# A change to a kernel

A Trainium2 kernel in raw Bass. Each change is traced through the code before it is run; then its result is given, and at the end why.

## The inputs

The reference program's inputs, by name, type and shape:

~~~text
x: float32 [8, 128, 512]
ctx_4096: float32 [8, 128, 512]
mask_BxSxS2_bk0: bool [8, 128, 128]
L0_attn_Wqkv: float32 [512, 384]
L0_attn_bqkv: float32 [384]
L0_attn_Wo: float32 [128, 512]
L0_attn_bo: float32 [512]
L0_xattn_position_bias: float32 [32, 128, 128]
L0_xattn_ln_weight: float32 [512]
L0_xattn_w_q: float32 [4096, 512]
L0_xattn_w_k: float32 [4096, 512]
L0_xattn_w_v: float32 [4096, 512]
L0_xattn_w_out: float32 [512, 4096]
L0_ffn_base_W: float32 [512, 512]
L0_ffn_router_W: float32 [8, 512]
L0_ffn_lora_A: float32 [8, 512, 16]
L0_ffn_lora_B: float32 [8, 16, 512]
~~~

## The kernel

This version passes the check below. Parts that the changes do not touch are left out, as marked.

~~~python
from contextlib import ExitStack
import concourse.bass as bass
from concourse import mybir
ALU = mybir.AluOpType
ACT = mybir.ActivationFunctionType
AX = mybir.AxisListType
F32 = mybir.dt.float32
F32R = mybir.dt.float32r
P = 128
B = 8
C = 512
KC = C // P
T = B * P
HEADS = 32
PAIR = 2
GROUPS = HEADS // PAIR
HALF = B // 2
BANK = 512
QUAD = 32
FFN_PARTS = 4
# ... lines 21 to 23 left out
QKV_COLS, OUT_COLS = slice(0, KC * 3 * P), slice(KC * 3 * P, KC * 3 * P + C)
# ... lines 25 to 28 left out
SLOTS = 7
A11_AT, S_C, S_D, A_LAST = slice(0, 1), slice(1, 3), slice(3, 5), slice(5, 7)
PIECE = PAIR * C
QKA, WV, WO, QKB = range(4)
Q_COLS, K_COLS = slice(0, C), slice(C, 2 * C)
LOOPED = 2 * (GROUPS - 2)
V1, V0, K0, Q0, K1 = range(LOOPED, LOOPED + 5)
FIRST = K1
# ... lines 37 to 40 left out
def decoder_kernel(nc, x, ctx_t, mask, w_qkv, b_qkv, w_o, b_o, ln_w, pos_bias, weights, w_base, w_routed, w_lora_b,
                   out):
    with ExitStack() as ctx:
# ... lines 44 to 48 left out
        def put(name, at, shape, dt=F32):
            return nc.alloc_sbuf_tensor_at(name, shape, dt, offset=at)
        def sb(name, shape, dt=F32):
# ... lines 52 to 54 left out
            return put(name, region(n), shape, dt)
        def sem(name):
            return ctx.enter_context(nc.semaphore(name))
        KB = 1024
        acc = sb("acc", [P, B, C])
        ctx_at, x_at = region(56 * KB), region(56 * KB)
        w_at, raw_at, st_at, rows_at, turn_at = (region(k * KB) for k in (28, 8, 16, 16, 8))
        tok_shape = [P, SLOTS, 2, BANK]
        tok_raw, tok = [], []
        for name, at in (("ctx", ctx_at), ("x", x_at)):
            tok.append([put(f"{name}_hi", at, tok_shape, F32R), put(f"{name}_lo", at + 28 * KB, tok_shape, F32R)])
            tok_raw.append(put(f"{name}_raw", at + 28 * KB, tok_shape))
        OF_CTX, OF_X = 0, 1
        w_shape = [P, SLOTS, 2 * P]
        w = [[put(f"w{p}_hi", w_at + 14 * KB * p, w_shape, F32R),
              put(f"w{p}_lo", w_at + 14 * KB * p + 7 * KB, w_shape, F32R)] for p in range(2)]
        w_sum = [put(f"w{p}_sum", w_at + 14 * KB * p + 7 * KB, w_shape) for p in range(2)]
        raw = [put(f"raw{p}", raw_at + 4 * KB * p, [P, 4, 2 * P]) for p in range(2)]
        last_raw = [t[:, :, :].rearrange("p (i j) n -> p i j n", i=PAIR)[:, :, 1, :] for t in raw]
        st = [put(f"st{p}", st_at + 8 * KB * p, [P, PAIR, 2, BANK]) for p in range(2)]
        turned = put("turned", turn_at, [P, PAIR, B, 4, QUAD])
        rows = put("rows", rows_at, [P, B, C])
        xt = [put("xt_hi", x_at, [P, KC, T], F32R), put("xt_lo", x_at + 16 * KB, [P, KC, T], F32R)]
        wq = [put("wq_hi", x_at + 32 * KB, [P, KC * 3 * P + C], F32R),
              put("wq_lo", x_at + 40 * KB, [P, KC * 3 * P + C], F32R)]
        ot0 = [put("ot0_hi", x_at + 48 * KB, [P, T], F32R), put("ot0_lo", x_at + 52 * KB, [P, T], F32R)]
        raw_a = put("raw_a", turn_at, [P, KC * 3 * P + C])
        qt0, kt0, vt0 = (put(n, rows_at + 4 * KB * i, [P, T]) for i, n in enumerate(("qt0", "kt0", "vt0")))
        probs0 = put("probs0", rows_at + 12 * KB, [P, B, P])
        probs0_t = put("probs0_t", turn_at + 2 * KB, [P, B, P])
        b_o_rows = put("b_o_rows", rows_at, [P, C])
        bias_mask = [put(f"bias_mask{j}", rows_at + 4 * KB * j, [P, B, P]) for j in range(PAIR)]
        mask_add = put("mask_add", rows_at + 8 * KB, [P, B, P])
        bias = put("bias", rows_at + 12 * KB, [P, PAIR, P])
        mask_raw = put("mask_raw", rows_at + 14 * KB, [P, B, P], mask.dtype)
# ... lines 90 to 95 stand in the diff
        by_block = [t[:, :, :].rearrange("p b n -> p (b n)").rearrange("p (c b q) -> p c b q", c=4, b=B)
                    for t in probs]
        weighed = [put("weighed0", w_at + 26 * KB, [P, HALF, P]), put("weighed1", rows_at + 14 * KB, [P, HALF, P])]
        ot = [put("ot_hi", ctx_at + 12 * KB, [P, PAIR, T], F32R), put("ot_lo", ctx_at + 20 * KB, [P, PAIR, T], F32R)]
        ffn_cols = KC * C + KC * ROUTED + C
        ffn = [put("ffn_hi", ctx_at + 28 * KB, [P, ffn_cols], F32R),
               put("ffn_lo", ctx_at + 42 * KB, [P, ffn_cols], F32R)]
        ffn_raw = put("ffn_raw", ctx_at + 42 * KB, [P, ffn_cols])
# ... lines 104 to 108 left out
        earlier = sb("earlier", [P, NE, NE])
# ... lines 110 to 132 left out
        base_s = [t[:, 0:KC * C].rearrange("p (c n) -> p c n", c=KC) for t in ffn]
        routed_s = [t[:, KC * C:KC * (C + ROUTED)].rearrange("p (c n) -> p c n", c=KC) for t in ffn]
        lora_b_s = [t[:, KC * (C + ROUTED):ffn_cols] for t in ffn]
        keys = nc.dram_tensor("keys", [GROUPS, P, PAIR * T], F32).ap()
        values = nc.dram_tensor("values", [GROUPS, QUAD, PAIR * B, 4, 4, QUAD], F32).ap()
        by_blocks = nc.dram_tensor("by_blocks", [PAIR, 4, QUAD, 4, B * QUAD], F32).ap()
        bank = [ctx.enter_context(nc.psum_tensor(f"bank{i}", [P, BANK], F32)) for i in range(8)]
        QK, SC, TO, VO = bank[0:2], bank[2:4], bank[4:6], bank[6:8]
# ... lines 141 to 143 left out
        LAST_OUT = (SC + QK + VO) + SC
# ... lines 145 to 147 left out
        raw_o_loaded = sem("raw_o_loaded")
        small_loaded = sem("small_loaded")
        b_o_loaded = sem("b_o_loaded")
        ctx_loaded = [sem(f"ctx_loaded{s}") for s in range(4)]
        raw_loaded = [sem(f"raw_loaded{p}") for p in range(2)]
        mask_loaded = sem("mask_loaded")
        bias_loaded = sem("bias_loaded")
# ... lines 155 to 161 stand in the diff
        stored = sem("stored")
        ident_ready = sem("ident_ready")
        const_step = sem("const_step")
        consts_ready = sem("consts_ready")
        stats_step = sem("stats_step")
        spread_step = sem("spread_step")
        spread_ready = sem("spread_ready")
# ... lines 169 to 196 left out
        product_done = sem("product_done")
# ... lines 198 to 203 left out
        wo_hi_ready = sem("wo_hi_ready")
        wo_lo_ready = sem("wo_lo_ready")
        scores_done = sem("scores_done")
# ... lines 207 to 212 left out
        probs_turned = sem("probs_turned")
        blocks_turned = sem("blocks_turned")
        probs_t0_copied = sem("probs_t0_copied")
        probs_t1_copied = sem("probs_t1_copied")
        pv_done = sem("pv_done")
        ot_hi_ready = sem("ot_hi_ready")
        ot_lo_ready = sem("ot_lo_ready")
        out_done = sem("out_done")
        out_added = sem("out_added")
# ... lines 222 to 237 left out
        def cols(i, n=P):
            return slice(n * i, n * (i + 1))
# ... lines 240 to 243 left out
        def _(sp):
# ... lines 245 to 249 left out
            def fetch_heads(p, g, part):
                for i in range(PAIR):
                    sp.dma_start(raw[p][:, 2 * i:2 * i + 2, :].rearrange("p j n -> p (j n)"),
                                 weights[g, (QKA, QKB)[i], :, part]).then_inc(raw_loaded[p], 16)
# ... lines 254 to 258 left out
            def fetch_out(g):
                for i in range(PAIR):
                    sp.dma_start(raw_o[:, cols(i, C)], weights[g, WO, :, cols(i, C)]).then_inc(raw_loaded[1], 16)
            def fetch_ctx(n, slot, k, j):
                sp.dma_start(tok_raw[OF_CTX][:, slot, :, :],
                             ctx_t[:, 2 * k:2 * k + 2, cols(j, BANK)]).then_inc(ctx_loaded[n], 16)
# ... lines 265 to 273 left out
            sp.wait_ge(scores_done, 2)
            sp.dma_start(b_o_rows[:, :], b_o.partition_broadcast(P)).then_inc(b_o_loaded, 16)
            def store_keys(k):
                sp.wait_ge(dve_took, 6 * k + 3)
                sp.wait_ge(act_took, 8 * k + 4)
                sp.dma_start(keys[k + 2], st[0][:, :, :, :].rearrange("p i j n -> p (i j n)")).then_inc(k_stored, 16)
# ... lines 280 to 285 left out
            def ahead(k, first=False):
                if not first:
# ... lines 288 to 294 left out
            ahead(0, first=True)
# ... lines 296 to 302 left out
            with sp.Fori(7, GROUPS - 4) as k:
# ... lines 304 to 313 left out
            store_values(GROUPS - 3, GROUPS - 1)
            sp.wait_ge(w_lo_ready[1], 2 * V0 + 2)
            fetch_heads(1, 0, Q_COLS)
            store_values(GROUPS - 2, 1)
            sp.wait_ge(w_lo_ready[0], 2 * K0 + 4)
            fetch_heads(0, 1, K_COLS)
# ... lines 320 to 327 stand in the diff
                                 values[g, :, :, a, :, :].rearrange("q b d n -> q b (d n)")).then_inc(v_loaded, 16)
            def fetch_bias(g):
                sp.wait_ge(bias_mask_ready, PAIR * g)
                sp.dma_start(bias[:, :, :], pos_bias[g]).then_inc(bias_loaded, 16)
            def store_blocks(g, j):
                sp.wait_ge(blocks_turned, 2 * (PAIR * g + j) + 2)
                sp.dma_start(by_blocks[j].rearrange("a k c n -> (a k) (c n)"),
                             by_block[j].rearrange("p c b q -> p (c b q)")).then_inc(blocks_stored[j], 16)
            def load_probs_t(g, j):
                sp.wait_ge(blocks_stored[j], 16 * g + 16)
                if not isinstance(g, int) or g:
                    sp.wait_ge(pv_done, 2 * PAIR * g + 2 * j)
                for c in range(4):
                    sp.dma_start(probs_t[j][cols(c, QUAD), :, :, :].rearrange("k a b q -> k a (b q)"),
                                 by_blocks[j, :, :, c, :].rearrange("a k n -> k a n")
                                 ).then_inc(probs_t_loaded[j], 16)
            def fetch_queries(g):
                sp.wait_ge(w_lo_ready[0], 4 * (Q_USE + g))
                fetch_heads(0, g, Q_COLS)
# ... lines 347 to 355 stand in the diff
            sp.wait_ge(w_lo_ready[0], 2 * K1 + 4)
            fetch_heads(0, 1, Q_COLS)
            store_blocks(0, 0)
# ... lines 359 to 366 stand in the diff
            def fetch_ffn():
                n = 0
                for src, width in ((w_base, KC * C), (w_routed, KC * ROUTED), (w_lora_b, C)):
# ... lines 370 to 384 stand in the diff
                if first:
                    fetch_ffn()
            refill(1, first=True)
            with sp.Fori(2, GROUPS - 2) as g:
                refill(g)
            refill(GROUPS - 2, ahead=1)
# ... lines 391 to 397 left out
        def _(pool):
# ... lines 399 to 428 left out
            def sum_weights(p, m, free=None, between=None):
                if free is not None:
                    pool.wait_ge(product_done, free[0])
# ... lines 432 to 439 left out
                if free is not None:
                    pool.wait_ge(product_done, free[1])
# ... lines 442 to 444 left out
            def sum_for(n):
                sum_weights(n % 2, n // 2, (SLOTS * (n - 1),) * 2)
            def sum_for_queries(g, between=None):
                done = SLOTS * (FIRST + g - 1)
                sum_weights(0, Q_USE + g, (done + 3, done + 5), between)
            def add_mask(g, j):
                pool.wait_ge(bias_loaded, 16 * (g + 1))
                if not isinstance(g, int) or g:
                    pool.wait_ge(scores_biased, 2 * (PAIR * g + j))
# ... lines 454 to 463 stand in the diff
            root(0, half(1), spans(0, 1))
            sum_weights(0, 0)
            pool.wait_ge(w_o_hi_ready, 1)
            pool.tensor_tensor(wq[1][:, OUT_COLS], raw_a[:, OUT_COLS], wq[0][:, OUT_COLS].bitcast(F32),
                               ALU.subtract).then_inc(w_o_lo_ready, 1)
            sum_weights(1, 0)
# ... lines 470 to 479 left out
            with pool.Fori(11, GROUPS - 2) as k:
                sum_weights(0, k, (SLOTS * (2 * k - 1),) * 2)
                sum_weights(1, k, (SLOTS * 2 * k,) * 2)
            for n in (V1, V0, K0, Q0, K1):
                sum_for(n)
            def normalise_probs(g, j, last=False):
                for i in range(2):
                    pool.wait_ge(scale_ready, 2 * (PAIR * g + j) + i + 1)
                    s = PAIR * g + j
                    if last and j:
                        pool.wait_ge(probs_turned, 2 + i + 1)
                    elif not isinstance(s, int) or s:
                        pool.wait_ge(blocks_turned, 2 * s - 1 + i)
                    pool.tensor_tensor(weighed[i][:, :, :], probs[j][:, half(i), :],
                                       row_scale[:, j, half(i)].unsqueeze(2).to_broadcast([P, HALF, P]),
# ... lines 495 to 502 stand in the diff
                at = cols(i, ffn_cols // FFN_PARTS)
                pool.tensor_tensor(ffn[1][:, at], ffn_raw[:, at], ffn[0][:, at].bitcast(F32),
                                   ALU.subtract).then_inc(ffn_lo_ready, 1)
            def pair(g, then=None, last=False):
                if not last:
                    sum_for_queries(g + 1)
# ... lines 509 to 522 stand in the diff
            root(2, half(1), spans(2, 1))
        @block.tensor
        def _(pe):
            def three_pass(out_ap, pairs, start=True, stop=True, again=False):
                n = len(pairs) * 3
                k = 0
                for lhs, rhs in pairs:
                    for a, b in ((0, 0), (0, 1), (1, 0)):
                        ins = pe.matmul(out_ap, lhs[a], rhs[b], start=start and k == 0, stop=stop and k == n - 1,
                                        skip_group_check=again)
                        k += 1
                return ins
            def turn_rows(layer, i):
                if i == 0 and layer:
                    pe.wait_ge(out_added, (0, B, B * (GROUPS + 1) - HALF)[layer])
# ... lines 538 to 558 left out
            def follow_rows(out_ap, lhs, i):
                for c in range(KC):
                    pe.wait_ge(xt_lo_ready, KC * i + c + 1)
                    ins = three_pass(out_ap, [(lhs(c), [s[:, c, cols(i, BANK)] for s in xt])],
                                     start=(c == 0), stop=(c == KC - 1))
                return ins
            def project_qkv(i, parts=(0, 1, 2)):
                for part in parts:
                    n = 3 * i + part
                    if n >= 2:
                        pe.wait_ge(qkv_copied, n - 1)
                    follow_rows(QK[n % 2][:, :], lambda c: [s[:, c, cols(part)] for s in w_qkv_s],
# ... lines 571 to 576 left out
            def scores(i, q, k):
                for t in range(HALF):
                    ins = pe.matmul(SC[i][:, cols(t)], q(HALF * i + t), k(HALF * i + t), start=True, stop=True)
                ins.then_inc(scores_done, 1)
            def own_scores(i):
                scores(i, lambda b: qt0[:, cols(b)], lambda b: kt0[:, cols(b)])
            def turn_probs(s, of, halves=(0, 1)):
                for i in halves:
# ... lines 585 to 588 left out
            def weigh_values(s, values_of, turned_probs, halves=(0, 1)):
                for i in halves:
                    pe.wait_ge((probs_t0_copied, probs_t1_copied)[i], s + 1)
# ... lines 592 to 598 left out
            def own_out(i):
                pe.wait_ge(ot_lo_ready, i + 1)
                pe.wait_ge(w_o_lo_ready, 1)
                for b in range(HALF * i, HALF * (i + 1)):
                    if i:
                        pe.wait_ge(out_added, b - HALF + 1)
                    elif b == len(SC):
                        pe.wait_ge(values_copied, 2)
                    three_pass(OWN_OUT[b][:, :], [([s[:, cols(b)] for s in ot0], w_o_s)]).then_inc(out_done, 1)
            def project(n, p, m, of, slots=range(SLOTS), odd=False, same=False, follow=None):
                y, other = (QK[1], QK[0]) if odd else (QK[0], QK[1])
                for s in slots:
# ... lines 611 to 624 left out
                    to = (y, other, y, other, y, other, y)[s]
                    three_pass(to[:, :],
                               [([h[:, s, cols(k)] for h in w[p]], [h[:, s, k, :] for h in tok[of]])
                                for k in range(2)], start=s in (0, 1, 5), again=True).then_inc(product_done, 1)
            def project_ctx(n, slots=range(SLOTS), **kw):
                project(n, n % 2, n // 2, OF_CTX, slots, odd=n % 2 == 1, **kw)
            def head_scores(g, j):
                s = PAIR * g + j + 1
                if j == 0 and (not isinstance(g, int) or g):
                    pe.wait_ge(out_added, B * g - 2)
# ... lines 635 to 641 stand in the diff
                    pe.wait_ge(probs_t_loaded[j], 64 * g + 64)
# ... lines 643 to 649 stand in the diff
                        b = HALF * i + t
                        ins = pe.matmul(TO[i][:, cols(t)], v[:, j, b, :], probs_t[j][:, :, b, :], start=True, stop=True)
                    ins.then_inc(pv_done, 1)
            def turn_last_probs(j):
                for i in range(2):
                    pe.wait_ge(probs_ready, 2 * (HEADS - 1 + j) + i + 1)
                    for t in range(HALF):
                        ins = pe.transpose(QK[i][:, cols(t)], weighed[i][:, t, :], ident[:, :])
                    ins.then_inc(probs_turned, 1)
            def project_out(g, some=range(B)):
                pe.wait_ge(wo_lo_ready, g + 1)
                for b in some:
                    if b == 0:
                        pe.wait_ge(ot_lo_ready, 2 + 2 * PAIR * g + 3)
                        pe.wait_ge(out_added, B * (g + 1))
                    elif b == 2:
                        pe.wait_ge(ot_lo_ready, 2 + 2 * PAIR * g + 4)
                    elif b == 4:
                        pe.wait_ge(scores_biased, 2 + 2 * PAIR * (g + 2))
                    elif b >= 6:
                        pe.wait_ge(out_added, B * (g + 1) + b - 5)
                    three_pass(OUT[b][:, :],
                               [([s[:, j, cols(b)] for s in ot], [s[:, j, :] for s in wo])
                                for j in range(PAIR)]).then_inc(out_done, 1)
# ... lines 674 to 706 left out
            with pe.Fori(7, GROUPS - 2) as k:
# ... lines 708 to 711 left out
            def project_queries(g, slots):
                project(FIRST + g, 0, Q_USE + g, OF_X, slots, same=True)
            pe.wait_ge(x_lo_ready, SLOTS)
# ... lines 715 to 718 left out
            project_ctx(K1, (0, 1))
            head_scores(0, 1)
            project_ctx(K1, range(2, SLOTS))
            def pair(g, first=False, last=False):
                project_queries(g, range(4))
                weigh_head_values(g - 1, 0)
# ... lines 725 to 733 stand in the diff
                    project_out(g - 1, range(6))
                    turn_last_probs(0)
                    project_out(g - 1, (6, 7))
                else:
                    project_out(g - 1)
            pair(1, first=True)
            with pe.Fori(2, GROUPS - 1) as g:
                pair(g)
            pair(GROUPS - 1, last=True)
# ... lines 743 to 749 stand in the diff
                pe.wait_ge(wo_lo_ready, GROUPS)
                pe.wait_ge(out_added, B * g + 6)
                pe.wait_ge(scores_biased, 2 * HEADS + 2)
                pe.wait_ge(ot_lo_ready, 2 * HEADS)
                part(0, 0)
                part(1, 0)
# ... lines 756 to 770 stand in the diff
                for pair_of in range(2):
                    for c in range(KC):
                        if pair_of == 0:
                            pe.wait_ge(xt_lo_ready, 2 * KC + KC * i + c + 1)
                        for n in range(2):
                            ins = three_pass(VO[n][:, slice(ROUTED_AT * pair_of, ROUTED_AT * pair_of + ROUTED)],
# ... lines 777 to 779 left out
            def base_out(i, some):
                for t in some:
# ... lines 782 to 786 left out
                    three_pass(BASE[t][:, :],
# ... lines 788 to 794 left out
            def lora(i):
                pe.wait_ge(mid_lo_ready, i + 1)
                for t in range(HALF):
                    b = HALF * i + t
                    three_pass(BASE[t][:, :], [([s[:, 0, cols(b)] for s in ot], lora_b_s)],
                               start=False).then_inc(ffn_done, 1)
            turn_rows(2, 0)
            pe.wait_ge(ffn_lo_ready, FFN_PARTS)
            pe.wait_ge(out_added, B * (GROUPS + 1))
# ... lines 804 to 815 left out
        def _(act):
            def split_rows(layer, i):
                for c in range(KC):
                    act.wait_ge(rows_t_done, 2 * KC * layer + KC * i + c + 1)
                    act.activation(xt[0][:, c, cols(i, BANK)], ROWS_T[layer][c][:, :], ACT.Copy,
# ... lines 821 to 827 left out
            def normalise(layer, i, some, last=True):
# ... lines 829 to 832 left out
                if last:
# ... lines 834 to 841 left out
            def copy_probs_t(s, to):
                act.wait_ge(probs_turned, 2 * s + 1)
                act.copy(to[:, half(0), :], tiles(TO[0])).then_inc(probs_t0_copied, 1)
            def split_out(s, to, halves=(0, 1)):
                for i in halves:
                    act.wait_ge(pv_done, 2 * s + i + 1)
                    act.copy(to(i), TO[i][:, :]).then_inc(ot_hi_ready, 1)
            def split_head_out(g, j):
                split_out(PAIR * g + j + 1, lambda i: ot[0][:, j, cols(i, BANK)])
            def copy_qkv(i, part):
                act.wait_ge(qkv_done, 3 * i + part + 1)
                act.activation((qt0, kt0, vt0)[part][:, cols(i, BANK)], QK[(3 * i + part) % 2][:, :], ACT.Identity,
                               bias=b_qkv_cols[:, part:part + 1]).then_inc(qkv_copied, 1)
            def ctx_high(slot):
# ... lines 856 to 860 left out
                act.copy(tok[OF_CTX][0][:, slot, :, :], tok_raw[OF_CTX][:, slot, :, :]).then_inc(ctx_hi_ready, 1)
            def x_high(slot):
# ... lines 863 to 866 left out
                act.copy(tok[OF_X][0][:, slot, :, :], tok_raw[OF_X][:, slot, :, :]).then_inc(x_hi_ready, 1)
            def high(p, m, part, free=None):
                if free is not None:
                    act.wait_ge(product_done, free)
                if part in (0, 3):
                    act.wait_ge(raw_loaded[p], 32 * (m + 1))
                else:
                    act.wait_ge(w_made[p], 4 * m + 2 * part)
                at = (A11_AT, S_C, S_D, A_LAST)[part]
                of = (raw[p][:, 0:1, :], w_sum[p][:, S_C, :], w_sum[p][:, S_D, :], last_raw[p])[part]
                act.copy(w[p][0][:, at, :], of).then_inc(w_hi_ready[p], 1)
            def take(n, which, to, odd=False):
                y, other = (QK[1], QK[0]) if odd else (QK[0], QK[1])
                slot = (0, 1, 2, 6)[which]
                act.wait_ge(product_done, SLOTS * n + slot + 1)
                i, j = ((0, 0), (1, 1), (0, 1), (1, 0))[which]
                act.copy(to[:, i, j, :], (y, other, y, y)[which][:, :]).then_inc(act_took, 1)
            act.wait_ge(raw_qkv_loaded, 16)
            act.copy(wq[0][:, QKV_COLS], raw_a[:, QKV_COLS]).then_inc(w_qkv_hi_ready, 1)
            split_rows(0, 0)
            act.wait_ge(raw_o_loaded, 16)
            act.copy(wq[0][:, OUT_COLS], raw_a[:, OUT_COLS]).then_inc(w_o_hi_ready, 1)
# ... lines 889 to 916 left out
            split_out(0, lambda i: ot0[0][:, cols(i, BANK)], (0,))
# ... lines 918 to 921 left out
            high(0, 1, 0, SLOTS)
            take(1, 1, st[1], odd=True)
            split_out(0, lambda i: ot0[0][:, cols(i, BANK)], (1,))
# ... lines 925 to 929 left out
            def take_first(n, k, of, then=None):
                odd, p = of == 1, 1 - of
                high(p, k, 0, SLOTS * n)
# ... lines 933 to 957 left out
            with act.Fori(9, GROUPS - 2) as k:
                keys_taken(k)
                values_taken(k)
            def take_last(n, of, odd=False, prepare=True):
                p, m = (n + 1) % 2, (n + 1) // 2
                for which in range(4):
                    if prepare:
                        high(p, m, which, SLOTS * n)
                    take(n, which, st[of], odd)
            act.wait_ge(k_stored, 16 * (GROUPS - 2))
            take_last(V1, 0)
            act.wait_ge(v_turned, 4 * (GROUPS - 2))
            take_last(V0, 1, odd=True)
            act.wait_ge(v_turned, 4 * (GROUPS - 1))
# ... lines 972 to 980 stand in the diff
            exponentials(1, 0, probs[0], 0)
            act.wait_ge(scores_done, 6)
            take(K1, 0, kt)
            take(K1, 1, kt)
            exponentials(1, 0, probs[0], 1)
            take(K1, 2, kt)
            high_for_queries(1, (0, 1))
            exponentials(2, 1, probs[1], 0)
            take(K1, 3, kt)
            high_for_queries(1, (2, 3))
            exponentials(2, 1, probs[1], 1)
            def pair(g, then=None, first=False, last=False):
                n = FIRST + g
                act.wait_ge(scores_done, 2 * PAIR * g + 2)
                take(n, 0, qt)
                take(n, 1, qt)
                take(n, 2, qt)
                if first:
                    high_out(0)
                split_head_out(g - 1, 0)
                take(n, 3, qt)
                if not last:
                    high_for_queries(g + 1, (0,))
                split_head_out(g - 1, 1)
                for i in range(2):
                    exponentials(PAIR * g + 1, 0, probs[0], i)
                if not last:
                    high_for_queries(g + 1, (1,))
                for i in range(2):
                    exponentials(PAIR * g + 2, 1, probs[1], i)
# ... lines 1011 to 1019 stand in the diff
                act.wait_ge(ffn_loaded, 48)
                at = cols(i, ffn_cols // FFN_PARTS)
                act.copy(ffn[0][:, at], ffn_raw[:, at]).then_inc(ffn_hi_ready, 1)
            def copy_last_probs(j):
# ... lines 1024 to 1032 stand in the diff
            copy_last_probs(1)
            split_head_out(GROUPS - 1, 1)
            normalise(2, 0, (0, 1))
            def split_last_rows(i):
                for c in range(KC):
                    act.wait_ge(rows_t_done, 4 * KC + KC * i + c + 1)
                    act.activation(xt[0][:, c, cols(i, BANK)], ROWS_T[2][c][:, :], ACT.Copy,
# ... lines 1040 to 1043 left out
            for i in range(2):
# ... lines 1045 to 1047 left out
                act.copy(ot[0][:, 0, cols(i, BANK)], TO[i][:, :]).then_inc(mid_hi_ready, 1)
        @block.vector
        def _(dve):
            def add_out(n, b, banks=None):
                dve.wait_ge(out_done, B * n + b + 1)
                of = (banks or OUT)[b]
                dve.tensor_tensor(acc[:, b, :], of[:, :], acc[:, b, :], ALU.add).then_inc(out_added, 1)
            def row_stats(layer, b):
                if layer == 0:
                    dve.wait_ge(x_loaded[b], 16)
                else:
                    dve.wait_ge(out_added, (0, 0, B * GROUPS)[layer] + b + 1)
# ... lines 1060 to 1096 left out
            def split_rows(layer, i, chunks=range(KC)):
                of_layer = {0: 0, 2: 1}[layer]
                for c in chunks:
                    dve.wait_ge(xt_hi_ready, 2 * KC * of_layer + KC * i + c + 1)
                    of, hi = ROWS_T[layer][c][:, :], xt[0][:, c, cols(i, BANK)].bitcast(F32)
                    dve.tensor_tensor(xt[1][:, c, cols(i, BANK)], of, hi, ALU.subtract).then_inc(xt_lo_ready, 1)
            def own_scores(i):
                dve.wait_ge(scores_done, i + 1)
                dve.tensor_scalar(probs0[:, half(i), :], tiles(SC[i]), SCORE_SCALE, None,
                                  ALU.mult).then_inc(scores_biased, 1)
            def take_scores(g, j, i):
                s = PAIR * g + j + 1
                dve.wait_ge(scores_done, 2 * s + i + 1)
# ... lines 1110 to 1126 left out
            def row_scales(g, j, i):
                s = PAIR * g + j + 1
                dve.wait_ge(exp_done, 2 * s + i + 1)
                dve.reciprocal(inv[:, j, half(i)], sums[:, j, half(i)]).then_inc(inv_ready, 1)
                dve.wait_ge(inv_ready, 2 * s + i + 1)
                dve.tensor_tensor(row_scale[:, j, half(i)], inv[:, j, half(i)], has_key[:, half(i)],
                                  ALU.mult).then_inc(scale_ready, 1)
            def copy_probs_t(s, to):
                dve.wait_ge(probs_turned, 2 * s + 2)
                dve.tensor_copy(to[:, half(1), :], tiles(TO[1])).then_inc(probs_t1_copied, 1)
# ... lines 1137 to 1141 left out
            def copy_last_probs(j):
                dve.wait_ge(probs_turned, 2 + 2 * j + 2)
                dve.tensor_copy(probs_t[j][:, :, half(1), :].rearrange("p a b q -> p b a q"),
                                QK[1][:, :].rearrange("p (b a q) -> p b a q", b=HALF, a=4)).then_inc(probs_t1_copied, 1)
            def split_out(s, hi, lo, halves=(0, 1)):
                for i in halves:
                    dve.wait_ge(ot_hi_ready, 2 * s + i + 1)
# ... lines 1149 to 1156 stand in the diff
                dve.wait_ge(w_hi_ready[p], 4 * m + part + 1)
                if part == 1:
                    dve.wait_ge(w_made[p], 4 * m + 3)
                dve.tensor_tensor(w[p][1][:, at, :], of, w[p][0][:, at, :].bitcast(F32),
                                  ALU.subtract).then_inc(w_lo_ready[p], 1)
            def take(n, which, to, odd=False):
                y, other = (QK[1], QK[0]) if odd else (QK[0], QK[1])
                dve.wait_ge(product_done, SLOTS * n + which + 4)
                dve.wait_ge(act_took, 4 * n + (3, 2, 1)[which])
                i, j = ((0, 1), (1, 1), (0, 0))[which]
                dve.tensor_tensor(to[:, i, j, :], (other, y, other)[which][:, :], to[:, i, j, :],
                                  ALU.add).then_inc(dve_took, 1)
            def ctx_sum(i):
# ... lines 1170 to 1175 left out
                to, a, b = ((1, 6, 0), (2, 3, 1), (4, 3, 6), (6, 5, 2))[i]
                dve.tensor_tensor(t[:, to, :, :], t[:, a, :, :], t[:, b, :, :], ALU.subtract).then_inc(ctx_made, 1)
# ... lines 1178 to 1202 left out
            def copy_values(i):
                dve.wait_ge(values_turned, i + 1)
                dve.tensor_copy(vt0[:, cols(i, BANK)], VO[i][:, :]).then_inc(values_copied, 1)
# ... lines 1206 to 1228 left out
            for part in range(4):
                low(1, 0, part)
# ... lines 1231 to 1238 left out
            for part in range(4):
                low(0, 1, part)
# ... lines 1241 to 1255 left out
            def lows(p, m):
                for part in range(4):
                    low(p, m, part)
# ... lines 1259 to 1276 left out
            def x_sum(*which):
                t = tok_raw[OF_X]
                dve.wait_ge(x_rows_copied, 2 * KC)
                for i in which:
                    if i in (1, 3):
                        dve.wait_ge(x_made, i)
                    to, a, b = ((1, 6, 0), (2, 3, 1), (4, 3, 6), (6, 5, 2))[i]
                    dve.tensor_tensor(t[:, to, :, :], t[:, a, :, :], t[:, b, :, :], ALU.subtract).then_inc(x_made, 1)
# ... lines 1285 to 1311 left out
            with dve.Fori(11, GROUPS - 2) as k:
# ... lines 1313 to 1325 left out
            def low_for_queries(g, part):
                low(0, Q_USE + g, part)
            for j in range(PAIR):
                dve.wait_ge(product_done, SLOTS * K1 + j + 1)
                for i in range(2):
                    take_scores(0, j, i)
                for i in range(2):
                    maxima(j + 1, j, probs[j], i)
# ... lines 1334 to 1356 stand in the diff
                take(n, 2, qt)
                for i in range(2):
                    take_scores(g, 0, i)
                for i in range(2):
                    maxima(PAIR * g + 1, 0, probs[0], i)
# ... lines 1362 to 1370 stand in the diff
                if not last:
                    turn_probs(g, 0, 0)
                    turn_probs(g, 0, 1)
                add_out(g, 2)
                if not last:
                    low_for_queries(g + 1, 0)
                add_out(g, 3)
                row_scales(g, 1, 0)
                row_scales(g, 1, 1)
                add_out(g, 4)
                if not last:
                    low_for_queries(g + 1, 1)
                add_out(g, 5)
                if last:
                    copy_last_probs(0)
# ... lines 1386 to 1400 stand in the diff
                    ins = dve.tensor_scalar(rows[:, b, :], acc[:, b, :], mean_var[:, b, 0:1], rstd[:, 0, b:b + 1],
                                            ALU.subtract, ALU.mult)
                ins.then_inc(rows_ready_v, 1)
            for b in range(HALF):
# ... lines 1405 to 1410 stand in the diff
            add_out(GROUPS, 5, LAST_OUT)
            normalise_last(0)
            add_out(GROUPS, 6, LAST_OUT)
            add_out(GROUPS, 7, LAST_OUT)
            row_stats(2, 4)
            split_rows(2, 0)
# ... lines 1417 to 1462 left out
            def split_mid(i):
                dve.wait_ge(mid_hi_ready, i + 1)
                dve.tensor_tensor(ot[1][:, 0, cols(i, BANK)], TO[i][:, :], ot[0][:, 0, cols(i, BANK)].bitcast(F32),
# ... lines 1466 to 1478 left out
def kernel(x, ctx_4096, mask_BxSxS2_bk0, L0_attn_Wqkv, L0_attn_bqkv, L0_attn_Wo, L0_attn_bo,
# ... lines 1480 to 1493 left out
    pieces[:, WO] = np.asarray(L0_xattn_w_out).T.reshape(GROUPS, PAIR, P, C).transpose(0, 2, 1, 3).reshape(
        GROUPS, P, PIECE)
    routed = np.zeros((C, ROUTED), f)
    routed[:, 0:NE * NR] = np.asarray(L0_ffn_lora_A).transpose(1, 0, 2).reshape(C, NE * NR)
    routed[:, NE * NR:NE * NR + NE] = np.asarray(L0_ffn_router_W).T
    arrays = {
        "x": np.asarray(x).transpose(1, 0, 2),
        "ctx_t": np.asarray(ctx_4096).reshape(T, KC, P).transpose(2, 1, 0),
        "mask": np.asarray(mask_BxSxS2_bk0).transpose(1, 0, 2),
        "w_qkv": chunked(L0_attn_Wqkv),
        "b_qkv": np.asarray(L0_attn_bqkv).reshape(3, P).T,
        "w_o": np.asarray(L0_attn_Wo),
        "b_o": np.asarray(L0_attn_bo),
        "ln_w": np.asarray(L0_xattn_ln_weight).reshape(KC, P).T,
        "pos_bias": np.asarray(L0_xattn_position_bias).reshape(GROUPS, PAIR, P, P).transpose(0, 2, 1, 3),
        "weights": pieces,
        "w_base": chunked(np.asarray(L0_ffn_base_W).T),
        "w_routed": chunked(routed),
        "w_lora_b": np.asarray(L0_ffn_lora_B).reshape(NE * NR, C),
# ... lines 1513 to 1519 left out
    args.append(nc.dram_tensor("out_rows", (P, B, C), F32, kind="ExternalOutput").ap())
# ... lines 1521 to 1523 left out
~~~

## The check

Each version is built for the chip and then run in the instruction-level simulator with its race detector on. The run must end, and the outputs must be finite and agree with the reference within bounds. A version can fail by a data race, a semaphore race, a deadlock, NaN or inf, wrong values, a read of memory that it has not written, or a refusal by the build. The simulator fills memory that was never written with NaN and refuses most reads of bytes that still belong to an earlier tile.

## Change 1, to the kernel above

~~~diff
--- before.py
+++ after.py
@@ -90,6 +90,7 @@
         kt, qt = st
         v = put("v", turn_at, [P, PAIR, B, P])
         wo = [put("wo_hi", w_at + 14 * KB, [P, PAIR, C], F32R), put("wo_lo", w_at + 18 * KB, [P, PAIR, C], F32R)]
+        wo_last = [put("wo_last_hi", w_at, [P, PAIR, C], F32R), put("wo_last_lo", w_at + 4 * KB, [P, PAIR, C], F32R)]
         raw_o = raw[1][:, :, :].rearrange("p a n -> p (a n)")
         probs = [put(f"probs{j + 1}", ctx_at + 4 * KB * j, [P, B, P]) for j in range(PAIR)]
         probs_t = [put("probs_t1", ctx_at + 8 * KB, [P, 4, B, QUAD]), put("probs_t2", w_at + 22 * KB, [P, 4, B, QUAD])]
@@ -155,7 +156,7 @@
         ffn_loaded = sem("ffn_loaded")
         k_stored = sem("k_stored")
         v_stored = sem("v_stored")
-        k_loaded = sem("k_loaded")
+        k_loaded = [sem(f"k_loaded{j}") for j in range(PAIR)]
         v_loaded = sem("v_loaded")
         blocks_stored = [sem(f"blocks_stored{j}") for j in range(PAIR)]
         probs_t_loaded = [sem(f"probs_t_loaded{j}") for j in range(PAIR)]
@@ -320,8 +321,10 @@
             store_values(GROUPS - 1, 0)
             sp.wait_ge(w_lo_ready[1], 2 * Q0 + 2)
             fetch_out(0)
-            def load_keys(g):
-                sp.dma_start(kt[:, :, :, :].rearrange("p i j n -> p (i j n)"), keys[g]).then_inc(k_loaded, 16)
+            def load_keys(g, j):
+                sp.wait_ge(scores_done, 2 * PAIR * (g - 1) + 2 * j + 4)
+                sp.dma_start(kt[:, j, :, :].rearrange("p j n -> p (j n)"),
+                             keys[g, :, cols(j, T)]).then_inc(k_loaded[j], 16)
             def load_values(g):
                 for a in range(4):
                     sp.dma_start(v[cols(a, QUAD), :, :, :].rearrange("q i b n -> q (i b) n"),
@@ -347,9 +350,6 @@
             def next_out(g):
                 sp.wait_ge(wo_lo_ready, g)
                 fetch_out(g)
-            def next_keys(g):
-                sp.wait_ge(scores_done, 2 * PAIR * g + 2)
-                load_keys(g)
             fetch_bias(1)
             sp.wait_ge(v_stored, 64 * GROUPS)
             load_values(0)
@@ -359,8 +359,8 @@
             sp.wait_ge(product_done, SLOTS * (K1 + 1))
             load_probs_t(0, 0)
             store_blocks(0, 1)
+            load_probs_t(0, 1)
             fetch_queries(2)
-            load_probs_t(0, 1)
             next_out(1)
             fetch_bias(2)
             sp.wait_ge(k_stored, 16 * (GROUPS - 2))
@@ -370,15 +370,16 @@
                     sp.dma_start(ffn_raw[:, n:n + width], src).then_inc(ffn_loaded, 16)
                     n += width
             def refill(g, first=False, ahead=2):
+                load_keys(g + 1, 0)
                 sp.wait_ge(pv_done, 2 * PAIR * g + 2)
                 load_values(g)
+                load_keys(g + 1, 1)
                 store_blocks(g, 0)
                 load_probs_t(g, 0)
-                next_keys(g + 1)
                 store_blocks(g, 1)
+                load_probs_t(g, 1)
                 if ahead == 2:
                     fetch_queries(g + 2)
-                load_probs_t(g, 1)
                 next_out(g + 1)
                 if ahead == 2:
                     fetch_bias(g + 2)
@@ -454,10 +455,10 @@
                 pool.tensor_tensor(bias_mask[j][:, :, :], mask_add[:, :, :],
                                    bias[:, j, :].unsqueeze(1).to_broadcast([P, B, P]),
                                    ALU.add).then_inc(bias_mask_ready, 1)
-            def low_out(g):
+            def low_out(g, to=wo):
                 pool.wait_ge(wo_hi_ready, g + 1)
-                pool.tensor_tensor(wo[1][:, :, :].rearrange("p j n -> p (j n)"), raw_o,
-                                   wo[0][:, :, :].rearrange("p j n -> p (j n)").bitcast(F32),
+                pool.tensor_tensor(to[1][:, :, :].rearrange("p j n -> p (j n)"), raw_o,
+                                   to[0][:, :, :].rearrange("p j n -> p (j n)").bitcast(F32),
                                    ALU.subtract).then_inc(wo_lo_ready, 1)
             root(0, slice(0, 2), 1)
             root(0, slice(2, HALF), 2)
@@ -495,8 +496,8 @@
                                        ALU.mult).then_inc(probs_ready, 1)
             add_mask(1, 0)
             sum_for_queries(1, lambda: normalise_probs(0, 0))
+            normalise_probs(0, 1)
             add_mask(1, 1)
-            normalise_probs(0, 1)
             low_out(0)
             def low_ffn(i):
                 pool.wait_ge(ffn_hi_ready, i + 1)
@@ -509,14 +510,16 @@
                 if then is not None:
                     then()
                 normalise_probs(g, 0, last)
+                if last:
+                    low_out(g, wo_last)
                 normalise_probs(g, 1, last)
-                low_out(g)
                 if not last:
+                    low_out(g)
                     add_mask(g + 1, 0)
                     add_mask(g + 1, 1)
-            for g in range(1, 2 + FFN_PARTS):
-                pair(g, (lambda: low_ffn(g - 2)) if g > 1 else None)
-            with pool.Fori(2 + FFN_PARTS, GROUPS - 1) as g:
+            for g in range(1, 3 + FFN_PARTS):
+                pair(g, (lambda: low_ffn(g - 3)) if g > 2 else None)
+            with pool.Fori(3 + FFN_PARTS, GROUPS - 1) as g:
                 pair(g)
             pair(GROUPS - 1, last=True)
             root(2, half(0), spans(2, 0))
@@ -635,7 +638,7 @@
                 for i in range(2):
                     pe.wait_ge(scores_biased, 2 * s - 2 + i + 1)
                     scores(i, lambda b: qt[:, j, b // HALF, cols(b % HALF)], lambda b: kt[:, j, b // HALF, cols(b % HALF)])
-            def weigh_head_values(g, j, last=False):
+            def weigh_head_values(g, j, halves=(0, 1), last=False):
                 s = PAIR * g + j + 1
                 pe.wait_ge(v_loaded, 64 * g + 64)
                 if not last:
@@ -643,7 +646,7 @@
                 pe.wait_ge(ot_lo_ready, 2 * s)
                 if j == 0:
                     pe.wait_ge(out_added, B * g + HALF)
-                for i in range(2):
+                for i in halves:
                     if last:
                         pe.wait_ge((probs_t0_copied, probs_t1_copied)[i], 1 + j + 1)
                     for t in range(HALF):
@@ -725,9 +728,11 @@
                 project_queries(g, range(4, SLOTS))
                 pe.wait_ge(dve_took, 3 * (FIRST + g) + 3)
                 if not first:
-                    pe.wait_ge(k_loaded, 16 * (g - 1))
+                    pe.wait_ge(k_loaded[0], 16 * (g - 1))
                 head_scores(g, 0)
                 weigh_head_values(g - 1, 1)
+                if not first:
+                    pe.wait_ge(k_loaded[1], 16 * (g - 1))
                 pe.wait_ge(act_took, 4 * (FIRST + g) + 4)
                 head_scores(g, 1)
                 if last:
@@ -743,7 +748,7 @@
             def last_out():
                 g = GROUPS - 1
                 def part(b, j):
-                    return three_pass(LAST_OUT[b][:, :], [([s[:, j, cols(b)] for s in ot], [s[:, j, :] for s in wo])],
+                    return three_pass(LAST_OUT[b][:, :], [([s[:, j, cols(b)] for s in ot], [s[:, j, :] for s in wo_last])],
                                       start=(j == 0), stop=(j == 1))
                 weigh_head_values(g, 0, last=True)
                 turn_last_probs(1)
@@ -756,15 +761,18 @@
                 pe.wait_ge(out_added, B * GROUPS)
                 part(4, 0)
                 part(5, 0)
-                weigh_head_values(g, 1, last=True)
+                weigh_head_values(g, 1, (0,), last=True)
                 part(2, 0)
                 part(3, 0)
-                for b in range(B):
-                    if b % HALF == 0:
-                        pe.wait_ge(ot_lo_ready, 2 * HEADS + 1 + b // HALF)
-                    if b >= 6:
-                        pe.wait_ge(out_added, B * GROUPS + b - 6 + 1)
-                        part(b, 0)
+                pe.wait_ge(ot_lo_ready, 2 * HEADS + 1)
+                for b in range(HALF):
+                    part(b, 1).then_inc(out_done, 1)
+                weigh_head_values(g, 1, (1,), last=True)
+                for b in (6, 7):
+                    pe.wait_ge(out_added, B * GROUPS + b - 6 + 1)
+                    part(b, 0)
+                pe.wait_ge(ot_lo_ready, 2 * HEADS + 2)
+                for b in range(HALF, B):
                     part(b, 1).then_inc(out_done, 1)
             last_out()
             def routed(i):
@@ -972,9 +980,9 @@
             take_last(K0, 0)
             act.wait_ge(v_turned, 4 * GROUPS)
             take_last(Q0, 1, odd=True)
-            def high_out(g):
+            def high_out(g, to=wo):
                 act.wait_ge(raw_loaded[1], 32 * (GROUPS + g + 1))
-                act.copy(wo[0][:, :, :].rearrange("p j n -> p (j n)"), raw_o).then_inc(wo_hi_ready, 1)
+                act.copy(to[0][:, :, :].rearrange("p j n -> p (j n)"), raw_o).then_inc(wo_hi_ready, 1)
             def high_for_queries(g, parts):
                 for part in parts:
                     high(0, Q_USE + g, part, SLOTS * (FIRST + g - 1) + (1, 3, 5, 7)[part])
@@ -1011,9 +1019,12 @@
                 if not last:
                     high_for_queries(g + 1, (2, 3))
                 if last:
+                    act.wait_ge(product_done, SLOTS * (FIRST + GROUPS))
+                    high_out(g, wo_last)
                     copy_last_probs(0)
-                act.wait_ge(out_done, B * (g + 1))
-                high_out(g)
+                else:
+                    act.wait_ge(out_done, B * (g + 1))
+                    high_out(g)
                 if then is not None:
                     then()
             def high_ffn(i):
@@ -1024,9 +1035,10 @@
                 act.wait_ge(probs_turned, 2 + 2 * j + 1)
                 act.copy(probs_t[j][:, :, half(0), :].rearrange("p a b q -> p b a q"),
                          QK[0][:, :].rearrange("p (b a q) -> p b a q", b=HALF, a=4)).then_inc(probs_t0_copied, 1)
-            for g in range(1, 1 + FFN_PARTS):
-                pair(g, lambda: high_ffn(g - 1), first=g == 1)
-            with act.Fori(1 + FFN_PARTS, GROUPS - 1) as g:
+            pair(1, first=True)
+            for g in range(2, 2 + FFN_PARTS):
+                pair(g, lambda: high_ffn(g - 2))
+            with act.Fori(2 + FFN_PARTS, GROUPS - 1) as g:
                 pair(g)
             pair(GROUPS - 1, last=True)
             split_head_out(GROUPS - 1, 0)
@@ -1149,8 +1161,9 @@
                     dve.tensor_tensor(lo(i), TO[i][:, :], hi(i).bitcast(F32), ALU.subtract).then_inc(ot_lo_ready, 1)
             def split_own_out(i):
                 split_out(0, lambda i: ot0[0][:, cols(i, BANK)], lambda i: ot0[1][:, cols(i, BANK)], (i,))
-            def split_head_out(g, j):
-                split_out(PAIR * g + j + 1, lambda i: ot[0][:, j, cols(i, BANK)], lambda i: ot[1][:, j, cols(i, BANK)])
+            def split_head_out(g, j, halves=(0, 1)):
+                split_out(PAIR * g + j + 1, lambda i: ot[0][:, j, cols(i, BANK)], lambda i: ot[1][:, j, cols(i, BANK)],
+                          halves)
             def low(p, m, part):
                 at = (A11_AT, S_C, S_D, A_LAST)[part]
                 of = (raw[p][:, 0:1, :], w_sum[p][:, S_C, :], w_sum[p][:, S_D, :], last_raw[p])[part]
@@ -1334,23 +1347,20 @@
             row_scales(0, 0, 0)
             row_scales(0, 0, 1)
             take(K1, 0, kt)
+            low_for_queries(1, 0)
             take(K1, 1, kt)
             turn_probs(0, 0, 0)
             turn_probs(0, 0, 1)
             take(K1, 2, kt)
-            low_for_queries(1, 0)
             low_for_queries(1, 1)
             row_scales(0, 1, 0)
-            row_scales(0, 1, 1)
             low_for_queries(1, 2)
             low_for_queries(1, 3)
+            row_scales(0, 1, 1)
             turn_probs(0, 1, 0)
             turn_probs(0, 1, 1)
-            def pair(g, first=False, last=False):
+            def pair(g, last=False):
                 n = FIRST + g
-                if not first:
-                    low_for_queries(g, 2)
-                    low_for_queries(g, 3)
                 take(n, 0, qt)
                 split_head_out(g - 1, 0)
                 take(n, 1, qt)
@@ -1362,9 +1372,9 @@
                 split_head_out(g - 1, 1)
                 for i in range(2):
                     take_scores(g, 1, i)
+                row_scales(g, 0, 0)
                 for i in range(2):
                     maxima(PAIR * g + 2, 1, probs[1], i)
-                row_scales(g, 0, 0)
                 row_scales(g, 0, 1)
                 add_out(g, 0)
                 add_out(g, 1)
@@ -1386,15 +1396,16 @@
                 else:
                     turn_probs(g, 1, 0)
                     turn_probs(g, 1, 1)
+                    low_for_queries(g + 1, 2)
+                    low_for_queries(g + 1, 3)
                 add_out(g, 6)
                 add_out(g, 7)
-            pair(1, first=True)
-            with dve.Fori(2, GROUPS - 1) as g:
+            with dve.Fori(1, GROUPS - 1) as g:
                 pair(g)
             pair(GROUPS - 1, last=True)
             split_head_out(GROUPS - 1, 0)
             copy_last_probs(1)
-            split_head_out(GROUPS - 1, 1)
+            split_head_out(GROUPS - 1, 1, (0,))
             def normalise_last(i):
                 dve.wait_ge(rstd_ready, spans(2, i))
                 for b in range(HALF * i + HALF // 2, HALF * (i + 1)):
@@ -1405,6 +1416,8 @@
                 add_out(GROUPS, b, LAST_OUT)
                 if b:
                     row_stats(2, b - 1)
+                if b == 2:
+                    split_head_out(GROUPS - 1, 1, (1,))
             row_stats(2, HALF - 1)
             spreads(2, half(0))
             add_out(GROUPS, 4, LAST_OUT)
~~~

### Trace

**Step 1. The hunks in order.**
- `wo_last` is placed at `w_at` (hi 0–4 KB, lo 4–8 KB), over w0.
- `k_loaded` becomes one semaphore per head.
- `load_keys(g, j)` loads one head's half of `kt` and carries its own `scores_done` wait. `next_keys` goes.
- SP preamble and `refill`: key loads move earlier, and `load_probs_t(·, 1)` goes ahead of `fetch_queries`.
- Pool: `low_out` takes a target. `normalise_probs(0, 1)` moves before `add_mask(1, 1)`. The last pair's `low_out` goes to `wo_last` between its normalisations. FFN parts shift by one trip.
- PE: `weigh_head_values` takes `halves`, there are two `k_loaded` waits, and `last_out` uses `wo_last` and splits the last weighing (banks TO, QK, SC, VO).
- Act: `high_out` takes a target, its last call waits on `product_done`, and the FFN shifts.
- DVE: `split_head_out` takes `halves`. Lows and row scales are reordered, the loop starts at 1, and the last split comes in two pieces.

**Step 2. `wo_last` space and ordering.** A `[P, 2, 512]` fp32 tile is 4 KB, so the pair covers `w_at`+0..8 KB: w0_hi (0–7) and the first KB of w0_lo. Is the last query product still reading w0? Act runs `act.wait_ge(product_done, SLOTS * (FIRST + GROUPS))`. Products are numbered 0..FIRST+15, 7 increments each, so this is all of them. Pool writes the lo half after `wo_hi_ready` 16, which follows. Whether an unprinted buffer also lies at `w_at` is left out. The printed `wo` (14–22), `probs_t2` (22–26) and `weighed0` (26–28) are clear.

**Step 3. Keys.** Head s = 2g+j+1 raises `scores_done` to 2s+2 = 4g+2j+4. `load_keys(g+1, j)` waits for 4g+2j+4: at g=1, 8 for j=0 and 10 for j=1. These are exactly the last reads of `kt[:, j]` by pair g. PE waits `k_loaded[j]` for 16(g−1): 16 at g=2, 224 at g=15. Loads are issued for 2..15, 14 of them, 224. One increment stream per semaphore and in-flight DMA holds, because the next load follows scores that waited on the previous one.

**Step 4. Can SP block itself?** `refill(g)` now stands at scores (g,0), then `pv_done` 4g+2, then scores (g,1), before `store_blocks(g, 0)`. Scores (g,1) need `weigh_head_values(g-1, 1)`, whose `probs_t_loaded[1]` came from refill g−1 (at g=1 from the preamble), and `scores_biased` 4g+4 from `take_scores(g, 0, ·)`. Neither needs this trip's block stores. `fetch_queries(g+2)` needs w_lo for g+1, which DVE now finishes at the end of pair g. No cycle shows.

**Step 5. DVE preamble.** `low_for_queries(1, 0)` now precedes `take(K1, 1, kt)`. It needs Act's part 0, which Act issues after `take(K1, 2, kt)`. DVE's preceding `take(K1, 0)` already waited `act_took` 4n+3, the same Act take. Part 0 then waits only for product slot 0 and the raw data, so it completes. Lows 2 and 3 before `row_scales(0, 1, 1)` need product 7 and `w_made` 4m+4. Pool's `between` is `normalise_probs(0, 0)`, which needs `row_scales(0, 0, ·)`, already done. Pool's `normalise_probs(0, 1)` needs blocks_turned 1 and 2, issued before. This closes.

**Step 6. DVE loop from 1.** Lows for g+1 parts 2 and 3 run in pair g under the `else` of `last`, so pair 14 prepares 15. The preamble prepares 1. The counts stay consecutive. `row_scales(g, 0, 0)` before the second `maxima` waits for the exponential of head (g,0), which precedes any need of the second maxima on Act.

**Step 7. FFN shift.** Act handles parts 0..3 at g=2..5, with its loop from 6. Pool handles parts 0..3 at g=3..6, with its loop from 7. `ffn_hi_ready` i+1 is raised a trip before Pool wants it.

**Step 8. Pool's last pair.** `low_out(15, wo_last)` waits `wo_hi_ready` 16. Act reaches it after both exponentials and `raw_loaded[1]` 1024, fed by `next_out(15)` after `wo_lo_ready` 15, from pair 14. Nothing there needs `normalise_probs(15, 1)`. No deadlock.

**Step 9. `last_out`, progress.** After half 0, PE wants `ot_lo_ready` 65, from DVE's `split_head_out(GROUPS - 1, 1, (0,))`. Parts (0..3, 1) follow, then half 1. DVE's second split sits after `add_out(16, 2)` and needs only Act's `ot_hi_ready` 66, from `pv_done` 66. PE's waits 129 and 130 are met by adds of b=0 and 1. Accumulation groups use different banks: SC, QK, VO, and SC again once freed. Progress is sound.

**Step 10. `last_out`, who guards QK?** `LAST_OUT = (SC + QK + VO) + SC`, so b=2 is QK[0] and b=3 is QK[1]. `turn_last_probs(1)` writes QK[0] and QK[1]. Then Act's `copy_last_probs(1)` reads `QK[0]` and increments `probs_t0_copied`, while DVE's reads `QK[1]` and increments `probs_t1_copied`. Which wait stands between DVE's read and `part(3, 0)`?

Before, `weigh_head_values(g, 1, last=True)` ran i=0 and i=1, waiting on both copy semaphores for 3, so both banks were drained ahead of parts 2 and 3. Now the order is `weigh_head_values(g, 1, (0,), last=True)`, `part(2, 0)`, `part(3, 0)`. With `for i in halves`, only `probs_t0_copied` ≥ 3 is waited on. `probs_t1_copied` ≥ 3 is first waited on in the `(1,)` call, after `part(3, 0)`.

**Step 11. Does another PE wait cover it?** The waits ahead of `part(3, 0)` are:
- `wo_lo_ready` 16, from Pool.
- `out_added` 126 and 128, from pair 15's `add_out`.
- `scores_biased` 66, from pair 15.
- `ot_lo_ready` 64 (2s with s=32), raised by DVE's `split_head_out(GROUPS - 1, 0)`, which stands immediately before `copy_last_probs(1)`.
- `v_loaded`.
- `probs_t0_copied` 3, from Act, whose copy waits `probs_turned` 5 only.

None comes from DVE's `copy_last_probs(1)` or later. `ot_lo_ready` 65 would cover it, being after the copy in DVE order, but PE waits for it only after `part(3, 0)`. So the matmul into QK[1] is unordered with DVE's copy from QK[1]. The Trainium skill's PSUM page says TensorE writing and VectorE reading one bank and quadrant together is a collision, and that PSUM must be guarded per bank.

**Step 12. Weighing.** Keys, queries, `wo_last` and the semaphore counts close. The missing `probs_t1_copied` wait before `part(3, 0)` is unordered on every schedule, since no chain of semaphores connects the two. The forecast is that the race detector reports a data race on PSUM bank QK[1] in the last pair. Wrong probabilities could follow if PE wins, but the race is met first.

Verdict before the run: it fails with a data race (chance of passing: 4 in 100).

### Result

The version failed with a data race.

~~~text
PsumBankConflict: PSUM bank conflict (core 0): PE WRITE(bank1) and the earlier DVE READ(bank1) both use PSUM bank 1, partitions 0-31, and nothing orders them: the earlier instruction is DVE instruction #1030 and engine PE is only synchronized with DVE instructions through #1029.
Prior Instruction I-6060 : DVE TensorCopy wait:S[probs_turned]>=6 out=[dt.float32@probs_t2_94_set+128:[[1024, 128], [32, 4], [256, 4], [1, 32]]] in=[dt.float32@bank1_set:[[512, 128], [1, 512]]]  update:S[probs_t1_copied]++1
Current Instruction I-3344 :  PE Matmult out=[dt.float32@bank1_set:[[512, 128], [1, 512]]] in=[dt.float32r@wo_last_hi_89_set:[[1024, 128], [1, 512]], dt.float32r@ot_hi_97_set+384:[[2048, 128], [1, 128]]] start_tensor_calc=True stop_tensor_calc=False tile_size=(128, 128) tile_position=(0, 0) 
~~~

## Trying a fix

Step 10 found it: bank1 is QK[1], the earlier read is DVE #1030 in `copy_last_probs(1)`, and PE's I-3344 is `part(3, 0)`. PE knows DVE only through #1029. The repair needs `probs_t1_copied` 3 before that matmul; the split weighing can stay.

~~~diff
--- before.py
+++ after.py
@@ -764,4 +764,5 @@
                 weigh_head_values(g, 1, (0,), last=True)
                 part(2, 0)
+                pe.wait_ge(probs_t1_copied, 3)
                 part(3, 0)
                 pe.wait_ge(ot_lo_ready, 2 * HEADS + 1)
~~~

DVE raises `probs_t1_copied` to 3 on the read itself: one own copy, then two last copies. That copy needs only `probs_turned` 6, which `turn_last_probs(1)` has already issued, so the wait cannot block PE forever. `part(2, 0)` is covered by `probs_t0_copied` 3. DVE's second split precedes `add_out` of b=3, so TO[1] is drained before `turn_rows(2, 0)`. The remaining risk is a left-out buffer over `wo_last` or a later fault in the tail. Chance of passing: 88 in 100.

The patched version passed the check.

The pass confirms that `probs_t1_copied` 3 orders `part(3, 0)` after the copy, without a deadlock; the patched version was not run on a chip. The patch cures the fault, keeps the split weighing, and gives up only `part(3, 0)` running ahead of that copy. "That copy needs only `probs_turned` 6" is true of its own wait; in DVE order it also follows `split_head_out(GROUPS - 1, 0)`, which waits `ot_hi_ready` 64. PE has passed `ot_lo_ready` 64 before the new wait, so that split is done and cannot hold the copy back. The "one own copy" in the count of 3 rests on a DVE call of `copy_probs_t` in left-out lines; the printed wait for `1 + j + 1` in `weigh_head_values` agrees with it.

## Why change 1 failed

The rule is in the Trainium skill's PSUM page: a TensorE write and a VectorE read in one bank and quadrant must be ordered, because where they overlap in time they collide, with an error and wrong data. Before the change, the two-half weighing call supplied that order for QK[0] and QK[1] through its copy waits. On a chip the missing order is real, and an overlap is harmful; how often the two overlap was not measured.

The trace in hindsight. The forecast was right, and by the true cause. Steps 10 and 11 decided it: they asked who drains QK[1] before `part(3, 0)`, then went through the PE waits ahead of it. Step 11's list is given as complete but is not: it leaves out `ot_lo_ready` 62, `out_added` 124 and the waits for 2 on both copy semaphores in `weigh_head_values(g, 0, last=True)`, and the `probs_ready` waits in `turn_last_probs(1)`. None of these reaches DVE's `copy_last_probs(1)`, so its conclusion stands. The recount holds: 4g+2j+4 for the keys, 224 for `k_loaded`, 1024 for `raw_loaded[1]`, 129 and 130 for `out_added`. The patched version's pass supports the closings on progress, keys and `wo_last` in steps 2 to 9. Step 2 left open whether an unprinted buffer shares `w_at`; the pass shows no conflict there. The trace named no second fault, and the run of the patched version showed none.

To carry over. When a call that waited for two halves is split so that one half runs later, list every PSUM bank or buffer its waits had released, and check that each write there is still ordered, by that wait or by another, after the last reader.
